# A change to a kernel

A Trainium2 kernel in Tile for eight cores. Each change is traced through the code before it is run; then its result is given, and at the end why.

## The inputs

From the reference program:

~~~python
kernel_name = 'mk_flamingo_gated_d1_seqx_r4_15c073'
~~~

The reference program's inputs, by name, type and shape, before any split over the cores:

~~~text
x: bfloat16 [4, 1024, 256]
ctx_1024: bfloat16 [4, 77, 256]
fside_1xSxS2_0: bfloat16 [1, 1024, 77]
g_xattn: bfloat16 [1]
g_ffn: bfloat16 [1]
L0_xattn_W1: bfloat16 [256, 256]
L0_xattn_b1: bfloat16 [256]
L0_xattn_W2: bfloat16 [256, 256]
L0_xattn_b2: bfloat16 [256]
L0_ffn_router_w: bfloat16 [256, 8]
L0_ffn_router_b: bfloat16 [8]
L0_ffn_w1: bfloat16 [8, 256, 2048]
L0_ffn_w2: bfloat16 [8, 1024, 256]
~~~

## The kernel

This version passes the check below.

~~~python
import concourse.bass as bass
from concourse import mybir, dve_ops
from concourse.libnrt import PhysicalAddress, get_dma_mask_from_physical, logical_to_physical_core_id
BF = mybir.dt.bfloat16
F32 = mybir.dt.float32
F16 = mybir.dt.float16
I16 = mybir.dt.int16
ALU = mybir.AluOpType
ACTF = mybir.ActivationFunctionType
AX = mybir.AxisListType
ENG = mybir.EngineType
BIG = 3.3895313892515355e38
GROUPS = [list(range(8))]
def input_shard_spec():
    return {
        "x": (("core_a", "core_b"), "hbm", None),
        "ctx_1024": (("core_a", "core_b"), None, None),
        "fside_1xSxS2_0": (None, "hbm", None),
    }
def kernel(tc, ins, outs):
    nc = tc.nc
    V, S, G, T = nc.vector, nc.scalar, nc.gpsimd, nc.tensor
    w1_d, w2_d = ins["L0_ffn_w1"], ins["L0_ffn_w2"]
    with tc.sbuf_pool(name="sb", bufs=1) as sb:
        def mk(name, shape, dt=F32, **k):
            return sb.tile(shape, dt, name=name, **k)
        fin = mk("fin", [128, 4, 256], BF)
        every = mk("every", [128, 8, 4, 256], BF)
        x2 = mk("x2", [128, 4, 256])
        x2n = mk("x2n", [128, 4, 256], BF)
        coef2 = mk("coef2", [128, 4])
        P = mk("P", [128, 4, 512], BF)
        PT = mk("PT", [128, 4, 4, 128], BF)
        yc = mk("yc", [128, 3 * 576], BF)
        idb = mk("idb", [128, 128], BF)
        ones = mk("ones", [128, 128], BF)
        gt = mk("gt", [128, 2])
        with tc.manual_schedule(engines={ENG.PE, ENG.DVE, ENG.Activation, ENG.Pool, ENG.SP}):
            body(tc, nc, V, S, G, T, ins, mk, sb, w1_d, w2_d, fin, x2, x2n, coef2, P, PT, yc, idb, ones, gt)
        ov = outs[0].rearrange("b (h p c) d -> p (b h) c d", h=2, c=4)
        with tc.collective(replica_groups=GROUPS, shared_outs=[every[:]], sems=4) as cc:
            for arm in tc.SwitchCoreId([ENG.Pool, ENG.SP, ENG.Activation], n=128):
                r = arm.logical % 8
                base = arm.logical - r
                phys = [logical_to_physical_core_id(base + q) for q in range(8)]
                if r != 0:
                    pa = PhysicalAddress.from_phys(phys[0], node_id=arm.pa.node_id)
                    mask = get_dma_mask_from_physical(phys[r], phys[0])
                    for c in range(4):
                        cc.remote_dma(every[:, r, c, :], fin[:, c, :], remote_sem=cc.sems[c], pid=pa.pnc, routing_id=pa.rid, dma_engine_mask=mask)
                else:
                    cc.wait_entry_barrier(synchronizes=[every[:]])
                    inc = sum(bin(get_dma_mask_from_physical(phys[q], phys[0])).count("1") for q in range(1, 8))
                    nc.scalar.dma_start(out=ov[:, 0], in_=fin[:])
                    for c in range(4):
                        cc.wait_inc(cc.sems[c], inc, acquire=[every[:, 1:8, c, :]])
                        eng = nc.sync if c % 2 == 0 else nc.scalar
                        eng.dma_start(out=ov[:, 1:8, c, :], in_=every[:, 1:8, c, :])
def body(tc, nc, V, S, G, T, ins, mk, sb, w1_d, w2_d, fin, x2, x2n, coef2, P, PT, yc, idb, ones, gt):
    x_d, ctx_d, mask_d = ins["x"], ins["ctx_1024"], ins["fside_1xSxS2_0"]
    cxx = mk("cxx", [77, 264], BF)
    W1 = mk("W1", [128, 2, 256], BF)
    W2 = mk("W2", [128, 2, 256], BF)
    x = mk("x", [128, 4, 256], BF)
    mask = mk("mask", [128, 4, 77], BF)
    brow = mk("brow", [1, 512], BF)
    Rw = mk("Rw", [128, 2, 8], BF)
    rowc = mk("rowc", [1, 10], BF)
    ctx = cxx[:, 0:256]
    S.preload_act_table_set("natural_log_exp_and_others")
    nc.sync.dma_start(out=ctx, in_=ctx_d[0])
    nc.scalar.dma_start(out=W1[:], in_=ins["L0_xattn_W1"].rearrange("(k p) d -> p k d", p=128))
    nc.sync.dma_start(out=W2[:], in_=ins["L0_xattn_W2"].rearrange("(k p) d -> p k d", p=128))
    nc.scalar.dma_start(out=x[:], in_=x_d[0].rearrange("(p c) d -> p c d", c=4))
    nc.sync.dma_start(out=brow[:, 0:256], in_=ins["L0_xattn_b1"].rearrange("(o e) -> o e", o=1))
    nc.sync.dma_start(out=brow[:, 256:512], in_=ins["L0_xattn_b2"].rearrange("(o e) -> o e", o=1))
    nc.scalar.dma_start(out=mask[:], in_=mask_d[0].rearrange("(p c) d -> p c d", c=4))
    nc.scalar.dma_start(out=Rw[:], in_=ins["L0_ffn_router_w"].rearrange("(k p) e -> p k e", p=128))
    zz = mk("zz", [128, 256], BF)
    xsb = mk("xsb", [128, 1536], BF)
    tri = mk("tri", [128, 128], BF)
    iot = mk("iot", [128, 512], F16)
    epsc = mk("epsc", [128, 1])
    segm = mk("segm", [128, 4, 8])
    ec = mk("ec", [128, 33], BF)
    V.memset(zz[:], 0.0)
    V.memset(ones[:], 1.0)
    V.memset(epsc[:], 1e-5)
    V.memset(segm[:], 1.0)
    V.memset(segm[:, :, 0:1], 0.0)
    V.memset(ec[:, 0:1], 0.0)
    V.memset(xsb[:, 1024:1536], 0.0)
    G.affine_select(out=idb[:], in_=ones[:], pattern=[[-1, 128]], compare_op=ALU.is_equal, fill=0.0, base=0, channel_multiplier=1)
    G.dma_start(out=rowc[:, 0:8], in_=ins["L0_ffn_router_b"].rearrange("(o e) -> o e", o=1))
    G.dma_start(out=rowc[:, 8:9], in_=ins["g_xattn"].rearrange("(o e) -> o e", o=1))
    G.dma_start(out=rowc[:, 9:10], in_=ins["g_ffn"].rearrange("(o e) -> o e", o=1))
    G.affine_select(out=tri[:], in_=ones[:], pattern=[[1, 128]], compare_op=ALU.is_gt, fill=0.0, base=0, channel_multiplier=-1)
    G.iota(iot[:], pattern=[[1, 512]], base=0, channel_multiplier=0, allow_small_or_imprecise_dtypes=True)
    w1 = [mk(f"w1_{e}", [128, 2, 2048], BF) for e in range(8)]
    w2 = [mk(f"w2_{e}", [128, 8, 256], BF) for e in range(8)]
    for e in range(8):
        nc.sync.dma_start(out=w1[e][:], in_=w1_d[e].rearrange("(k p) h -> p k h", p=128))
        nc.sync.dma_start(out=w2[e][:], in_=w2_d[e].rearrange("(f p) d -> p f d", p=128))
    with tc.psum_pool(name="psA", bufs=1) as pA:
        def pt(name):
            return pA.tile([128, 4, 128], BF, name=name, tag="t", bufs=2)
        def ptf(name):
            return pA.tile([128, 512], F32, name=name, tag="t", bufs=2)
        def pm(name):
            return pA.tile([128, 512], F32, name=name, tag="m", bufs=2)
        def mm(out, l, r, start=False, stop=True):
            T.matmul(out, l, r, start=start, stop=stop, skip_group_check=True)
        t_c = pt("t_c")
        m_h = pm("m_h")
        av = [pA.tile([128, 512], F32, name=f"av{c}") for c in range(4)]
        ex, cb, sm, tb = av[0][:, 272:274], av[0][:, 280:357], av[1][:, 272:320], av[2]
        def warm(n, dst=None):
            dst = av[3][:, 0:256] if dst is None else dst
            for _ in range(n):
                mm(dst, zz[:, 0:128], zz[:], start=True)
        warm(13)
        ctxT = mk("ctxT", [128, 2, 77], BF)
        W1T = mk("W1T", [128, 2, 256], BF)
        W2T = mk("W2T", [128, 2, 256], BF)
        for k in range(2):
            T.transpose(t_c[:, k, 0:77], cxx[:, k * 128:(k + 1) * 128], idb[0:77, 0:77])
        S.copy(ctxT[:], t_c[:, 0:2, 0:77])
        for W, WT, eng in ((W1, W1T, V.tensor_copy), (W2, W2T, S.copy)):
            t = pt("t_w")
            for k in range(2):
                for o in range(2):
                    T.transpose(t[:, k * 2 + o, :], W[:, o, k * 128:(k + 1) * 128], idb[:])
            eng(WT[:].rearrange("p k d -> p (k d)"), t[:].rearrange("p a b -> p (a b)"))
        warm(2)
        def split(name, m, scale=None):
            hi, lo = mk(name + "h", [128, 2, 77], BF), mk(name + "l", [128, 2, 77], BF)
            src = m[:, 0:154].rearrange("p (k n) -> p k n", k=2)
            if scale is None:
                S.copy(hi[:], src)
                V.tensor_tensor(lo[:], src, hi[:], ALU.subtract)
            else:
                S.activation(hi[:], src, ACTF.Copy, scale=scale)
                V.scalar_tensor_tensor(lo[:], src, scale, hi[:], ALU.mult, ALU.subtract)
            return hi, lo
        def part(m, w, r, start=False, stop=False):
            for o in range(2):
                for k in range(2):
                    mm(m[:, o * 77:(o + 1) * 77], w[:, k, o * 128:(o + 1) * 128], r[:, k, :], start=start and o == 0 and k == 0, stop=stop and k == 1)
        def bias(m, lo):
            for o in range(2):
                mm(m[:, o * 77:(o + 1) * 77], brow[0:1, lo + o * 128:lo + (o + 1) * 128], ones[0:1, 0:77], stop=False)
        part(m_h, W1T, ctxT, start=True)
        bias(m_h, 0)
        for o in range(2):
            for k in range(2):
                mm(ex[:, o:o + 1], W1T[:, k, o * 128:(o + 1) * 128], ones[:, 0:1], start=(k == 0 and o == 0), stop=(k == 1))
        hh, hl = split("h", m_h)
        nm1 = mk("nm1", [128, 2])
        W1f = mk("W1f", [128, 2, 256])
        W1h = mk("W1h", [128, 2, 256], BF)
        W1l = mk("W1l", [128, 2, 256], BF)
        S.activation(nm1[:], ex, ACTF.Copy, scale=-1.0 / 256)
        for o in range(2):
            G.tensor_scalar(W1f[:, o, :], W1[:, o, :], nm1[:, o:o + 1], None, ALU.add)
        xT = mk("xT", [128, 2, 4, 128], BF)
        bb = mk("bb", [128, 4, 128], BF)
        for j in range(4):
            mm(tb[:, j * 128:(j + 1) * 128], brow[0:1, j * 128:(j + 1) * 128], ones[0:1, :], start=True)
        tx = []
        for k in range(2):
            t = pt("t_x")
            for c in range(4):
                T.transpose(t[:, c, :], x[:, c, k * 128:(k + 1) * 128], idb[:])
            tx.append(t)
            if k == 0:
                m_kp = pm("m_kp")
                part(m_kp, W2T, hh, start=True)
                bias(m_kp, 256)
                part(m_kp, W2T, hl, stop=True)
        S.copy(bb[:].rearrange("p a b -> p (a b)"), tb[:])
        st = mk("st", [128, 4, 6])
        mv = mk("mv", [128, 4, 2])
        V.bn_stats(st[:, 0, :], x[:, 0, :])
        V.bn_stats(st[:, 1, :], x[:, 1, :])
        warm(1)
        kph, kpl = split("kp", m_kp, 1.0 / 16)
        for o in range(2):
            S.activation(W1h[:, o, :], W1[:, o, :], ACTF.Identity, bias=nm1[:, o:o + 1])
        V.tensor_copy(xT[:, 0], tx[0][:])
        m_u = pm("m_u")
        part(m_u, W2, kph, start=True)
        part(m_u, W2, kpl, stop=True)
        for o in range(2):
            mm(cb, bb[:, 2 + o, :], kph[:, o, :], start=(o == 0), stop=False)
        for o in range(2):
            mm(cb, bb[:, 2 + o, :], kpl[:, o, :], stop=False)
        mm(sm[:, 0:10], ones[0:1, :], rowc[:], start=True)
        for k in range(2):
            mm(sm[:, 16:24], ones[:], Rw[:, k, :], stop=(k == 1))
        warm(1)
        uh, ul = split("u", m_u)
        S.copy(xT[:, 1], tx[1][:])
        G.tensor_tensor(W1l[:], W1f[:], W1h[:], ALU.subtract)
        V.bn_stats(st[:, 2, :], x[:, 2, :])
        V.bn_stats(st[:, 3, :], x[:, 3, :])
        m_M = pm("m_M")
        for o in range(2):
            mm(cb, bb[:, o, :], uh[:, o, :], stop=False)
        part(m_M, W1h, uh, start=True)
        for o in range(2):
            mm(cb, bb[:, o, :], ul[:, o, :], stop=(o == 1))
        part(m_M, W1h, ul)
        part(m_M, W1l, uh, stop=True)
        lnv = mk("lnv", [128, 4])
        nrs = mk("nrs", [128, 4])
        std = mk("std", [128, 4, 1])
        for c in range(4):
            V.bn_aggr(mv[:, c, :], st[:, c, :])
        S.activation(lnv[:], mv[:, :, 1], ACTF.Ln, bias=epsc[:])
        S.activation(std[:, :, 0], lnv[:], ACTF.Exp, scale=0.5)
        ms = mk("ms", [128, 4, 77])
        mc = mk("mc", [128, 4, 77])
        G.tensor_tensor(ms[:], mask[:], std[:].to_broadcast([128, 4, 77]), ALU.mult)
        warm(2)
        mh, ml = split("M", m_M)
        S.activation(nrs[:], lnv[:], ACTF.Exp, scale=-0.5)
        for c in range(4):
            V.scalar_tensor_tensor(mc[:, c, :], cb, std[:, c, :], ms[:, c, :], ALU.mult, ALU.add)
        V.tensor_scalar(nrs[:], nrs[:], -1.0, None, ALU.mult)
        sps = pm("m_s")
        spv = sps[:, 0:308].rearrange("p (c n) -> p c n", c=4)
        for c in range(4):
            for k in range(2):
                mm(spv[:, c, :], xT[:, k, c, :], mh[:, k, :], start=(k == 0 and c == 0), stop=False)
        for c in range(4):
            for k in range(2):
                mm(spv[:, c, :], xT[:, k, c, :], ml[:, k, :], stop=(k == 1))
        Rp = mk("Rp", [128, 2, 8])
        Rh = mk("Rh", [128, 2, 8], BF)
        Rl = mk("Rl", [128, 2, 8], BF)
        crl = mk("crl", [77, 8], BF)
        rbs = mk("rbs", [128, 1, 8])
        gq = mk("gq", [128, 2])
        sc = mk("sc", [128, 4, 77])
        nmx = mk("nmx", [128, 4])
        pe = mk("pe", [128, 4, 77])
        ssum = mk("ssum", [128, 4])
        for c in range(4):
            V.custom_op(dve_ops.TENSOR_TENSOR_REDUCE_ADD_MIN, out=sc[:, c, :], in0=spv[:, c, :], in1=mc[:, c, :],
                        s0=BIG, s1=nrs[:, c:c + 1], accum_out=nmx[:, c:c + 1])
            S.activation(pe[:, c, :], sc[:, c, :], ACTF.Exp, scale=-1.0, bias=nmx[:, c:c + 1], accum_out=ssum[:, c:c + 1])
        for k in range(2):
            V.scalar_tensor_tensor(Rp[:, k, :], sm[:, 16:24], -1.0 / 256, Rw[:, k, :], ALU.mult, ALU.add)
        V.tensor_scalar(gq[:], sm[:, 8:10], 40.0, -40.0, ALU.min, ALU.max)
        V.tensor_copy(Rh[:], Rp[:])
        V.tensor_copy(rbs[:, 0, :], sm[:, 0:8])
        V.tensor_tensor(Rl[:], Rp[:], Rh[:], ALU.subtract)
        S.activation(gq[:], gq[:], ACTF.Exp, scale=-2.0)
        for c in range(4):
            mm(av[c][:, 0:256], idb[:], x[:, c, :], start=True, stop=False)
        cr = ptf("cr")
        for k in range(2):
            mm(cr[0:77, 0:8], ctxT[:, k, :], Rh[:, k, :], start=(k == 0), stop=False)
            mm(cr[0:77, 0:8], ctxT[:, k, :], Rl[:, k, :], stop=(k == 1))
        zt = pm("m_z")
        zv = zt[:, 0:32].rearrange("p (c e) -> p c e", c=4)
        for c in range(4):
            for k in range(2):
                mm(zv[:, c, :], xT[:, k, c, :], Rh[:, k, :], start=(k == 0 and c == 0), stop=False)
                mm(zv[:, c, :], xT[:, k, c, :], Rl[:, k, :], stop=False)
        S.copy(cxx[:, 256:264], cr[0:77, 0:8])
        rcs = mk("rcs", [128, 4, 1])
        rg = mk("rg", [128, 4, 1])
        V.reciprocal(rcs[:, :, 0], ssum[:])
        V.tensor_scalar(gt[:], gq[:], 1.0, None, ALU.add)
        V.tensor_scalar(gq[:], gq[:], -1.0, 1.0, ALU.mult, ALU.add)
        V.reciprocal(gt[:], gt[:])
        V.tensor_tensor(gt[:], gt[:], gq[:], ALU.mult)
        V.tensor_tensor(crl[:], cr[0:77, 0:8], cxx[:, 256:264], ALU.subtract)
        ph = mk("ph", [128, 4, 77], BF)
        pl = mk("pl", [128, 4, 77], BF)
        phT = mk("phT", [77, 4, 128], BF)
        plT = mk("plT", [77, 4, 128], BF)
        th, tl = pt("t_h"), pt("t_l")
        for q in range(2):
            cs = slice(2 * q, 2 * q + 2)
            V.scalar_tensor_tensor(ph[:, cs, :], pe[:, cs, :], gt[:, 0:1], rcs[:, cs, :].to_broadcast([128, 2, 77]), ALU.mult, ALU.mult)
            if q == 0:
                V.tensor_scalar(rg[:, :, 0], rcs[:, :, 0], gt[:, 0:1], None, ALU.mult)
            for c in range(2 * q, 2 * q + 2):
                V.scalar_tensor_tensor(pl[:, c, :], pe[:, c, :], rg[:, c, :], ph[:, c, :], ALU.mult, ALU.subtract)
            for c in range(2 * q, 2 * q + 2):
                T.transpose(th[0:77, c, :], ph[:, c, :], idb[:])
            S.copy(phT[:, cs, :], th[0:77, cs, :])
            for c in range(2 * q, 2 * q + 2):
                T.transpose(tl[0:77, c, :], pl[:, c, :], idb[:])
            if q == 0:
                S.copy(plT[:, cs, :], tl[0:77, cs, :])
            else:
                V.tensor_copy(plT[:, cs, :], tl[0:77, cs, :])
        st2 = mk("st2", [128, 4, 6])
        mv2 = mk("mv2", [128, 4, 2])
        for c in range(4):
            mm(av[c][:, 0:256], phT[:, c, :], cxx[:, 0:256], stop=False)
            mm(av[c][:, 0:256], plT[:, c, :], cxx[:, 0:256])
            mm(zv[:, c, :], phT[:, c, :], cxx[:, 256:264], stop=False)
            mm(zv[:, c, :], plT[:, c, :], cxx[:, 256:264], stop=False)
            mm(zv[:, c, :], phT[:, c, :], crl[:])
            V.bn_stats(st2[:, c, :], av[c][:, 0:256])
        for c in range(4):
            V.bn_aggr(mv2[:, c, :], st2[:, c, :])
        rs2 = mk("rs2", [128, 4, 1])
        nmr = mk("nmr", [128, 4])
        S.activation(rs2[:, :, 0], mv2[:, :, 1], ACTF.Ln, bias=epsc[:])
        S.activation(rs2[:, :, 0], rs2[:, :, 0], ACTF.Exp, scale=-0.5)
        dmy = ptf("dmy")
        warm(12, dmy[:, 0:256])
        lg = mk("lg", [128, 4, 8])
        lm = mk("lm", [128, 4, 1])
        eq = mk("eq", [128, 4, 8])
        cu = mk("cu", [128, 4, 8])
        oh = mk("oh", [128, 8, 4], BF)
        ge = mk("ge", [128, 4, 8])
        gs = mk("gs", [128, 4])
        V.tensor_tensor(lg[:], zv, rs2[:].to_broadcast([128, 4, 8]), ALU.mult)
        V.scalar_tensor_tensor(nmr[:], mv2[:, :, 0], -1.0, rs2[:, :, 0], ALU.mult, ALU.mult)
        V.tensor_tensor(lg[:], lg[:], rbs[:].to_broadcast([128, 4, 8]), ALU.add)
        V.tensor_reduce(out=lm[:, :, 0], in_=lg[:], axis=AX.X, op=ALU.max)
        for c in range(4):
            S.activation(x2n[:, c, :], av[c][:, 0:256], ACTF.Identity, bias=nmr[:, c:c + 1], scale=rs2[:, c, :])
        V.tensor_tensor(eq[:], lg[:], lm[:].to_broadcast([128, 4, 8]), ALU.is_equal)
        V.tensor_tensor_scan(cu[:].rearrange("p c e -> p (c e)"), segm[:].rearrange("p c e -> p (c e)"), eq[:].rearrange("p c e -> p (c e)"), 0.0, ALU.mult, ALU.add)
        V.scalar_tensor_tensor(oh[:].rearrange("p e c -> p c e"), cu[:], 1.0, eq[:], ALU.is_equal, ALU.mult)
        ohf = oh[:].rearrange("p e c -> p (e c)")
        V.tensor_tensor_scan(ec[:, 1:33], ones[:, 0:32], ohf, 0.0, ALU.mult, ALU.add)
        V.tensor_tensor(ge[:], lg[:], lm[:].to_broadcast([128, 4, 8]), ALU.subtract)
        cnt = ptf("cnt")
        mm(cnt[:, 0:32], tri[:], ohf, start=True, stop=False)
        mm(cnt[:, 0:32], ones[:], ec[:, 0:32])
        mm(cnt[:, 64:97], ones[:], ec[:])
        warm(3, dmy[:, 0:256])
        slo = mk("slo", [128, 8, 4])
        slot = mk("slot", [128, 4])
        V.tensor_tensor(slo[:], cnt[:, 0:32].rearrange("p (e c) -> p e c", e=8), oh[:], ALU.mult)
        V.tensor_reduce(out=slot[:], in_=slo[:].rearrange("p e c -> p c e"), axis=AX.X, op=ALU.add)
        for c in range(4):
            V.tensor_scalar(P[:, c, :], iot[:], slot[:, c:c + 1], None, ALU.is_equal)
        bss = mk("bss", [1, 36])
        S.copy(bss[:, 0:33], cnt[0:1, 64:97])
        S.activation(ge[:], ge[:], ACTF.Exp)
        for c in range(4):
            S.copy(x2[:, c, :], av[c][:, 0:256])
        S.preload_act_table_set("silu_and_others")
        io = mk("io", [1, 24], I16)
        nn = mk("nn", [1, 8])
        big = mk("big", [1, 1], mybir.dt.int32)
        b4 = bss[:].rearrange("p (e c) -> p e c", c=4)
        G.tensor_tensor(nn[:], b4[:, 1:9, 0], b4[:, 0:8, 0], ALU.subtract)
        G.tensor_scalar(io[:, 16:24], nn[:], 1.0, None, ALU.max)
        V.tensor_reduce(out=big[:], in_=nn[:], axis=AX.X, op=ALU.max)
        G.tensor_copy(io[:, 0:8], b4[:, 0:8, 0])
        G.tensor_scalar(io[:, 8:16], b4[:, 0:8, 0], 511.0, None, ALU.min)
    def regs(eng, nm, lo):
        r = [eng.alloc_register(f"{nm}{i}") for i in range(8)]
        eng.load(r, io[0:1, lo:lo + 8])
        return r
    def shp(eng, nr, base, second):
        sr = [eng.shape_register(base + i) for i in range(8)]
        for i in range(0, 8, 4):
            eng.move_shape(sr[i:i + 4], [[(1, nr[j])] + second for j in range(i, i + 4)])
        return sr
    why = "prefix sums of 512 one-hot tokens lie in range"
    xr = [mk(f"xr{e}", [128, 2, 512], BF) for e in range(8)]
    with tc.psum_pool(name="psB", bufs=1, reuse_waits="tile") as pB:
        xs = pB.tile([128, 2, 512], F32, name="xs")
        for k in range(2):
            for c in range(4):
                T.matmul(xs[:, k, :], x2n[:, c, k * 128:(k + 1) * 128], P[:, c, :], start=(c == 0), stop=(c == 3), skip_group_check=True)
        S.copy(xsb[:, 0:512], xs[:, 0, :])
        S.copy(xsb[:, 512:768], xs[:, 1, 0:256])
        V.tensor_copy(xsb[:, 768:1024], xs[:, 1, 256:512])
    nT = regs(T, "nT", 16)
    nS = regs(S, "nS", 16)
    nV = regs(V, "nV", 16)
    oC = regs(V, "oC", 8)
    oV = regs(V, "oV", 0)
    shT = shp(T, nT, 0, [])
    shV = shp(V, nV, 0, [])
    shV2 = shp(V, nV, 8, [(512, 2)])
    shV3 = shp(V, nV, 16, [(576, 2)])
    oC = [nc.s_assert_within(V.snap(r), 0, 511, skip_runtime_bounds_check_because=why) for r in oC]
    oV = [nc.s_assert_within(V.snap(r), 0, 512, skip_runtime_bounds_check_because=why) for r in oV]
    nbig = nc.values_load(big[0:1, 0:1], engines=[ENG.PE, ENG.DVE, ENG.Activation], min_val=0, max_val=512, skip_runtime_bounds_check_because=why)
    semx = [tc.alloc_semaphore(f"semx{e}") for e in range(8)]
    semy = tc.alloc_semaphore("semy")
    def fetch(e):
        with tc.tile_critical(done={(semx[e], 1): [xsb, xr[e]]}):
            V.custom_op(
                dve_ops.TENSOR_SCALAR_MUL_SAT,
                out=xr[e][:].shape_from_register(shV2[e]),
                in0=xsb[:, bass.ds(oC[e], 1024)].rearrange("p (k n) -> p k n", k=2).shape_from_register(shV2[e]),
                s0=1.0, s1=1.0, imm2=BIG,
            ).then_inc(semx[e], 1)
    def store(e, y, sh, n):
        with tc.tile_critical(done={(semy, 1): [y, yc]}):
            V.custom_op(
                dve_ops.TENSOR_SCALAR_MUL_SAT,
                out=yc[:, bass.ds(oV[e], 1152)].rearrange("p (k n) -> p k n", k=2)[:, :, 0:n].shape_from_register(shV3[e]),
                in0=y[:].shape_from_register(sh[e]),
                s0=1.0, s1=1.0, imm2=BIG,
            ).then_inc(semy, 1)
    def experts(F, cap):
        tg = f"{cap}"
        yb = 2
        with tc.psum_pool(name="psC" + tg, bufs=1, reuse_waits="tile") as pC:
            shS = shp(S, nS, 0, [] if F == 1 else [(cap, F)])
            shY = shV2 if F == 1 else shp(V, nV, 24, [(cap, 2)])
            nu = 8 // F
            units = [(e, f) for e in range(8) for f in range(nu)]
            hs, yt = {}, {}
            def first(u):
                e, fu = units[u]
                sh = shT[e]
                a = pC.tile([128, F, cap], F32, name="a" + tg, tag="ag", bufs=8 - 4 // F)
                g = pC.tile([128, F, cap], F32, name="g" + tg, tag="ag", bufs=8 - 4 // F)
                for dst, base in ((a, 0), (g, 1024)):
                    for j in range(F):
                        col = base + (fu * F + j) * 128
                        for k in range(2):
                            T.matmul(dst[:, j, :].shape_from_register(sh), w1[e][:, k, col:col + 128], xr[e][:, k, 0:cap].shape_from_register(sh), start=(k == 0), stop=(k == 1))
                sl = sb.tile([128, F, cap], BF, name="sl" + tg, tag="sl", bufs=3)
                h = sb.tile([128, F, cap], BF, name="h" + tg, tag="h", bufs=3)
                q = (lambda t: t[:, 0, :]) if F == 1 else (lambda t: t[:])
                S.activation(q(sl).shape_from_register(shS[e]), q(a).shape_from_register(shS[e]), ACTF.Silu)
                for j in range(F):
                    V.custom_op(dve_ops.TENSOR_MUL_SAT, out=h[:, j, :].shape_from_register(shV[e]), in0=g[:, j, :].shape_from_register(shV[e]),
                                in1=sl[:, j, :].shape_from_register(shV[e]), s0=BIG, s1=-BIG)
                hs[u] = h
            def second(u):
                e, fu = units[u]
                sh = shT[e]
                if fu == 0:
                    yt[e] = pC.tile([128, 2, cap], F32, name="y" + tg, tag="y", bufs=2)
                y = yt[e]
                for j in range(F):
                    for dk in range(2):
                        f = fu * F + j
                        T.matmul(y[:, dk, :].shape_from_register(sh), w2[e][:, f, dk * 128:(dk + 1) * 128], hs[u][:, j, :].shape_from_register(sh),
                                 start=(f == 0 and (dk == 0 or F == 1)), stop=(f == 7), skip_group_check=True)
                if fu == nu - 1:
                    store(e, y, shY, cap)
            fetch(0)
            LA = 2
            N = len(units)
            for u in range(N + LA):
                if u < N:
                    first(u)
                    if units[u][1] == 0 and units[u][0] < 7:
                        fetch(units[u][0] + 1)
                if u >= LA:
                    second(u - LA)
                if u in (2 * nu + 2, 3 * nu + 2, 4 * nu + 2, 5 * nu + 2):
                    b = (u - 2 * nu - 2) // nu
                    t = pC.tile([128, 4, 128], BF, name="ptp" + tg, tag="ag", bufs=8 - 4 // F)
                    for c in range(4):
                        T.transpose(t[:, c, :], P[:, c, b * 128:(b + 1) * 128], idb[:])
                    V.tensor_copy(PT[:, b], t[:])
    with tc.If(nbig > 256) as cond:
        experts(1, 512)
    with cond.Else():
        experts(2, 256)
    V.tensor_reduce(out=gs[:], in_=ge[:], axis=AX.X, op=ALU.add)
    V.reciprocal(coef2[:], gs[:])
    V.tensor_scalar(coef2[:], coef2[:], gt[:, 1:2], None, ALU.mult)
    with tc.psum_pool(name="psD", bufs=1, reuse_waits="tile") as pD:
        ys = mk("ys", [128, 4, 256], BF)
        yT = [pD.tile([128, 2, 256], BF, name=f"yT{q}") for q in range(2)]
        for b in range(4):
            for dk in range(2):
                T.transpose(yT[b // 2][:, b % 2, dk * 128:(dk + 1) * 128], yc[:, dk * 576 + b * 128:dk * 576 + (b + 1) * 128], idb[:])
        S.copy(ys[:, 0:2, :], yT[0][:])
        V.tensor_copy(ys[:, 2:4, :], yT[1][:])
        for c in range(4):
            o = pD.tile([128, 256], F32, name="o", tag="o", bufs=4)
            for b in range(4):
                T.matmul(o[:], PT[:, b, c, :], ys[:, b, :], start=(b == 0), stop=(b == 3))
            V.scalar_tensor_tensor(fin[:, c, :], o[:], coef2[:, c:c + 1], x2[:, c, :], ALU.mult, ALU.add)
~~~

## The check

Each version is built for the chip and then run in the instruction-level simulator with its race detector on. The run must end, and the outputs must be finite and agree with the reference within bounds. A version can fail by a data race, a semaphore race, a deadlock, NaN or inf, wrong values, a read of memory that it has not written, or a refusal by the build. The simulator fills memory that was never written with NaN and refuses most reads of bytes that still belong to an earlier tile. Tile gives a tile its slot at its first write; tiles of one tag take their slots in the order in which the code first writes them, while other ready work may be reordered; a deadlock over slots is found when the kernel is built.

## Change 1, to the kernel above

~~~diff
--- before.py
+++ after.py
@@ -76,8 +76,9 @@
     nc.sync.dma_start(out=brow[:, 256:512], in_=ins["L0_xattn_b2"].rearrange("(o e) -> o e", o=1))
     nc.scalar.dma_start(out=mask[:], in_=mask_d[0].rearrange("(p c) d -> p c d", c=4))
     nc.scalar.dma_start(out=Rw[:], in_=ins["L0_ffn_router_w"].rearrange("(k p) e -> p k e", p=128))
+    consts = {e: {v: e.to_reg(v) for v in vs} for e, vs in ((T, (1,)), (S, (1, 2, 256)), (V, (1, 2, 256, 512, 576)))}
     zz = mk("zz", [128, 256], BF)
-    xsb = mk("xsb", [128, 1536], BF)
+    xsb = mk("xsb", [128, 3 * 576], BF)
     tri = mk("tri", [128, 128], BF)
     iot = mk("iot", [128, 512], F16)
     epsc = mk("epsc", [128, 1])
@@ -89,7 +90,8 @@
     V.memset(segm[:], 1.0)
     V.memset(segm[:, :, 0:1], 0.0)
     V.memset(ec[:, 0:1], 0.0)
-    V.memset(xsb[:, 1024:1536], 0.0)
+    V.memset(xsb[:, 512:576], 0.0)
+    V.memset(xsb[:, 1088:1728], 0.0)
     G.affine_select(out=idb[:], in_=ones[:], pattern=[[-1, 128]], compare_op=ALU.is_equal, fill=0.0, base=0, channel_multiplier=1)
     G.dma_start(out=rowc[:, 0:8], in_=ins["L0_ffn_router_b"].rearrange("(o e) -> o e", o=1))
     G.dma_start(out=rowc[:, 8:9], in_=ins["g_xattn"].rearrange("(o e) -> o e", o=1))
@@ -154,14 +156,18 @@
         for o in range(2):
             for k in range(2):
                 mm(ex[:, o:o + 1], W1T[:, k, o * 128:(o + 1) * 128], ones[:, 0:1], start=(k == 0 and o == 0), stop=(k == 1))
+        st = mk("st", [128, 4, 6])
+        mv = mk("mv", [128, 4, 2])
+        V.bn_stats(st[:, 0, :], x[:, 0, :])
         hh, hl = split("h", m_h)
         nm1 = mk("nm1", [128, 2])
-        W1f = mk("W1f", [128, 2, 256])
         W1h = mk("W1h", [128, 2, 256], BF)
         W1l = mk("W1l", [128, 2, 256], BF)
         S.activation(nm1[:], ex, ACTF.Copy, scale=-1.0 / 256)
         for o in range(2):
-            G.tensor_scalar(W1f[:, o, :], W1[:, o, :], nm1[:, o:o + 1], None, ALU.add)
+            S.activation(W1h[:, o, :], W1[:, o, :], ACTF.Identity, bias=nm1[:, o:o + 1])
+        def w1lo(o):
+            V.scalar_tensor_tensor(W1l[:, o, :], W1[:, o, :], nm1[:, o:o + 1], W1h[:, o, :], ALU.add, ALU.subtract)
         xT = mk("xT", [128, 2, 4, 128], BF)
         bb = mk("bb", [128, 4, 128], BF)
         for j in range(4):
@@ -177,56 +183,49 @@
                 part(m_kp, W2T, hh, start=True)
                 bias(m_kp, 256)
                 part(m_kp, W2T, hl, stop=True)
-        S.copy(bb[:].rearrange("p a b -> p (a b)"), tb[:])
-        st = mk("st", [128, 4, 6])
-        mv = mk("mv", [128, 4, 2])
-        V.bn_stats(st[:, 0, :], x[:, 0, :])
-        V.bn_stats(st[:, 1, :], x[:, 1, :])
-        warm(1)
+        for c in range(1, 4):
+            V.bn_stats(st[:, c, :], x[:, c, :])
+        warm(2)
         kph, kpl = split("kp", m_kp, 1.0 / 16)
-        for o in range(2):
-            S.activation(W1h[:, o, :], W1[:, o, :], ACTF.Identity, bias=nm1[:, o:o + 1])
-        V.tensor_copy(xT[:, 0], tx[0][:])
+        S.copy(xT[:, 0], tx[0][:])
+        for c in range(4):
+            V.bn_aggr(mv[:, c, :], st[:, c, :])
+        w1lo(0)
         m_u = pm("m_u")
         part(m_u, W2, kph, start=True)
         part(m_u, W2, kpl, stop=True)
-        for o in range(2):
-            mm(cb, bb[:, 2 + o, :], kph[:, o, :], start=(o == 0), stop=False)
-        for o in range(2):
-            mm(cb, bb[:, 2 + o, :], kpl[:, o, :], stop=False)
         mm(sm[:, 0:10], ones[0:1, :], rowc[:], start=True)
         for k in range(2):
             mm(sm[:, 16:24], ones[:], Rw[:, k, :], stop=(k == 1))
-        warm(1)
+        warm(2)
         uh, ul = split("u", m_u)
-        S.copy(xT[:, 1], tx[1][:])
-        G.tensor_tensor(W1l[:], W1f[:], W1h[:], ALU.subtract)
-        V.bn_stats(st[:, 2, :], x[:, 2, :])
-        V.bn_stats(st[:, 3, :], x[:, 3, :])
+        w1lo(1)
+        V.tensor_copy(xT[:, 1], tx[1][:])
+        S.copy(bb[:].rearrange("p a b -> p (a b)"), tb[:])
         m_M = pm("m_M")
-        for o in range(2):
-            mm(cb, bb[:, o, :], uh[:, o, :], stop=False)
         part(m_M, W1h, uh, start=True)
-        for o in range(2):
-            mm(cb, bb[:, o, :], ul[:, o, :], stop=(o == 1))
         part(m_M, W1h, ul)
         part(m_M, W1l, uh, stop=True)
+        terms = [(bb[:, 2 + o, :], t_[:, o, :]) for t_ in (kph, kpl) for o in range(2)]
+        terms += [(bb[:, o, :], t_[:, o, :]) for t_ in (uh, ul) for o in range(2)]
+        for i, (l, r) in enumerate(terms):
+            mm(cb, l, r, start=(i == 0), stop=(i == 7))
         lnv = mk("lnv", [128, 4])
         nrs = mk("nrs", [128, 4])
         std = mk("std", [128, 4, 1])
-        for c in range(4):
-            V.bn_aggr(mv[:, c, :], st[:, c, :])
+        mh, ml = split("M", m_M)
         S.activation(lnv[:], mv[:, :, 1], ACTF.Ln, bias=epsc[:])
         S.activation(std[:, :, 0], lnv[:], ACTF.Exp, scale=0.5)
+        S.activation(nrs[:], lnv[:], ACTF.Exp, scale=-0.5)
+        smb = mk("smb", [128, 32])
+        S.copy(smb[:, 0:10], sm[:, 0:10])
+        S.copy(smb[:, 16:24], sm[:, 16:24])
         ms = mk("ms", [128, 4, 77])
         mc = mk("mc", [128, 4, 77])
         G.tensor_tensor(ms[:], mask[:], std[:].to_broadcast([128, 4, 77]), ALU.mult)
-        warm(2)
-        mh, ml = split("M", m_M)
-        S.activation(nrs[:], lnv[:], ACTF.Exp, scale=-0.5)
+        G.tensor_scalar(nrs[:], nrs[:], -1.0, None, ALU.mult)
         for c in range(4):
             V.scalar_tensor_tensor(mc[:, c, :], cb, std[:, c, :], ms[:, c, :], ALU.mult, ALU.add)
-        V.tensor_scalar(nrs[:], nrs[:], -1.0, None, ALU.mult)
         sps = pm("m_s")
         spv = sps[:, 0:308].rearrange("p (c n) -> p c n", c=4)
         for c in range(4):
@@ -239,49 +238,54 @@
         Rh = mk("Rh", [128, 2, 8], BF)
         Rl = mk("Rl", [128, 2, 8], BF)
         crl = mk("crl", [77, 8], BF)
-        rbs = mk("rbs", [128, 1, 8])
         gq = mk("gq", [128, 2])
         sc = mk("sc", [128, 4, 77])
         nmx = mk("nmx", [128, 4])
         pe = mk("pe", [128, 4, 77])
         ssum = mk("ssum", [128, 4])
+        rbs = smb[:, 0:8].rearrange("p (o e) -> p o e", o=1)
+        G.tensor_scalar(gq[:], smb[:, 8:10], 40.0, -40.0, ALU.min, ALU.max)
+        G.tensor_scalar(smb[:, 16:24], smb[:, 16:24], -1.0 / 256, None, ALU.mult)
+        for k in range(2):
+            G.tensor_tensor(Rp[:, k, :], smb[:, 16:24], Rw[:, k, :], ALU.add)
+        G.tensor_copy(Rh[:], Rp[:])
+        G.tensor_tensor(Rl[:], Rp[:], Rh[:], ALU.subtract)
+        S.activation(gq[:], gq[:], ACTF.Exp, scale=-2.0)
         for c in range(4):
             V.custom_op(dve_ops.TENSOR_TENSOR_REDUCE_ADD_MIN, out=sc[:, c, :], in0=spv[:, c, :], in1=mc[:, c, :],
                         s0=BIG, s1=nrs[:, c:c + 1], accum_out=nmx[:, c:c + 1])
-            S.activation(pe[:, c, :], sc[:, c, :], ACTF.Exp, scale=-1.0, bias=nmx[:, c:c + 1], accum_out=ssum[:, c:c + 1])
-        for k in range(2):
-            V.scalar_tensor_tensor(Rp[:, k, :], sm[:, 16:24], -1.0 / 256, Rw[:, k, :], ALU.mult, ALU.add)
-        V.tensor_scalar(gq[:], sm[:, 8:10], 40.0, -40.0, ALU.min, ALU.max)
-        V.tensor_copy(Rh[:], Rp[:])
-        V.tensor_copy(rbs[:, 0, :], sm[:, 0:8])
-        V.tensor_tensor(Rl[:], Rp[:], Rh[:], ALU.subtract)
-        S.activation(gq[:], gq[:], ACTF.Exp, scale=-2.0)
-        for c in range(4):
-            mm(av[c][:, 0:256], idb[:], x[:, c, :], start=True, stop=False)
         cr = ptf("cr")
         for k in range(2):
             mm(cr[0:77, 0:8], ctxT[:, k, :], Rh[:, k, :], start=(k == 0), stop=False)
             mm(cr[0:77, 0:8], ctxT[:, k, :], Rl[:, k, :], stop=(k == 1))
+        for c in range(4):
+            S.activation(pe[:, c, :], sc[:, c, :], ACTF.Exp, scale=-1.0, bias=nmx[:, c:c + 1], accum_out=ssum[:, c:c + 1])
+            if c == 0:
+                S.copy(cxx[:, 256:264], cr[0:77, 0:8])
+        V.tensor_tensor(crl[:], cr[0:77, 0:8], cxx[:, 256:264], ALU.subtract)
+        warm(6)
+        for c in range(4):
+            mm(av[c][:, 0:256], idb[:], x[:, c, :], start=True, stop=False)
         zt = pm("m_z")
         zv = zt[:, 0:32].rearrange("p (c e) -> p c e", c=4)
         for c in range(4):
             for k in range(2):
                 mm(zv[:, c, :], xT[:, k, c, :], Rh[:, k, :], start=(k == 0 and c == 0), stop=False)
                 mm(zv[:, c, :], xT[:, k, c, :], Rl[:, k, :], stop=False)
-        S.copy(cxx[:, 256:264], cr[0:77, 0:8])
         rcs = mk("rcs", [128, 4, 1])
         rg = mk("rg", [128, 4, 1])
-        V.reciprocal(rcs[:, :, 0], ssum[:])
         V.tensor_scalar(gt[:], gq[:], 1.0, None, ALU.add)
         V.tensor_scalar(gq[:], gq[:], -1.0, 1.0, ALU.mult, ALU.add)
         V.reciprocal(gt[:], gt[:])
         V.tensor_tensor(gt[:], gt[:], gq[:], ALU.mult)
-        V.tensor_tensor(crl[:], cr[0:77, 0:8], cxx[:, 256:264], ALU.subtract)
+        V.reciprocal(rcs[:, :, 0], ssum[:])
         ph = mk("ph", [128, 4, 77], BF)
         pl = mk("pl", [128, 4, 77], BF)
         phT = mk("phT", [77, 4, 128], BF)
         plT = mk("plT", [77, 4, 128], BF)
         th, tl = pt("t_h"), pt("t_l")
+        dmz = pm("dmz")
+        warm(6, dmz[:, 0:256])
         for q in range(2):
             cs = slice(2 * q, 2 * q + 2)
             V.scalar_tensor_tensor(ph[:, cs, :], pe[:, cs, :], gt[:, 0:1], rcs[:, cs, :].to_broadcast([128, 2, 77]), ALU.mult, ALU.mult)
@@ -324,7 +328,7 @@
         gs = mk("gs", [128, 4])
         V.tensor_tensor(lg[:], zv, rs2[:].to_broadcast([128, 4, 8]), ALU.mult)
         V.scalar_tensor_tensor(nmr[:], mv2[:, :, 0], -1.0, rs2[:, :, 0], ALU.mult, ALU.mult)
-        V.tensor_tensor(lg[:], lg[:], rbs[:].to_broadcast([128, 4, 8]), ALU.add)
+        V.tensor_tensor(lg[:], lg[:], rbs.to_broadcast([128, 4, 8]), ALU.add)
         V.tensor_reduce(out=lm[:, :, 0], in_=lg[:], axis=AX.X, op=ALU.max)
         for c in range(4):
             S.activation(x2n[:, c, :], av[c][:, 0:256], ACTF.Identity, bias=nmr[:, c:c + 1], scale=rs2[:, c, :])
@@ -339,56 +343,52 @@
         mm(cnt[:, 0:32], ones[:], ec[:, 0:32])
         mm(cnt[:, 64:97], ones[:], ec[:])
         warm(3, dmy[:, 0:256])
+        bss = mk("bss", [1, 36])
+        nn = mk("nn", [1, 8])
+        big = mk("big", [1, 1], mybir.dt.int32)
+        b4 = bss[:].rearrange("p (e c) -> p e c", c=4)
+        S.copy(bss[:, 0:33], cnt[0:1, 64:97])
+        G.tensor_tensor(nn[:], b4[:, 1:9, 0], b4[:, 0:8, 0], ALU.subtract)
         slo = mk("slo", [128, 8, 4])
         slot = mk("slot", [128, 4])
         V.tensor_tensor(slo[:], cnt[:, 0:32].rearrange("p (e c) -> p e c", e=8), oh[:], ALU.mult)
         V.tensor_reduce(out=slot[:], in_=slo[:].rearrange("p e c -> p c e"), axis=AX.X, op=ALU.add)
         for c in range(4):
             V.tensor_scalar(P[:, c, :], iot[:], slot[:, c:c + 1], None, ALU.is_equal)
-        bss = mk("bss", [1, 36])
-        S.copy(bss[:, 0:33], cnt[0:1, 64:97])
+            if c == 2:
+                V.tensor_reduce(out=big[:], in_=nn[:], axis=AX.X, op=ALU.max)
         S.activation(ge[:], ge[:], ACTF.Exp)
-        for c in range(4):
-            S.copy(x2[:, c, :], av[c][:, 0:256])
         S.preload_act_table_set("silu_and_others")
         io = mk("io", [1, 24], I16)
-        nn = mk("nn", [1, 8])
-        big = mk("big", [1, 1], mybir.dt.int32)
-        b4 = bss[:].rearrange("p (e c) -> p e c", c=4)
-        G.tensor_tensor(nn[:], b4[:, 1:9, 0], b4[:, 0:8, 0], ALU.subtract)
         G.tensor_scalar(io[:, 16:24], nn[:], 1.0, None, ALU.max)
-        V.tensor_reduce(out=big[:], in_=nn[:], axis=AX.X, op=ALU.max)
         G.tensor_copy(io[:, 0:8], b4[:, 0:8, 0])
-        G.tensor_scalar(io[:, 8:16], b4[:, 0:8, 0], 511.0, None, ALU.min)
+        for k in range(2):
+            xs = pm(f"xs{k}")
+            for c in range(4):
+                mm(xs[:], x2n[:, c, k * 128:(k + 1) * 128], P[:, c, :], start=(c == 0), stop=(c == 3))
+            S.copy(xsb[:, k * 576:k * 576 + 512], xs[:])
+            for c in range(k, k + 1 + 2 * k):
+                S.copy(x2[:, c, :], av[c][:, 0:256])
+        warm(10, dmy[:, 0:256])
     def regs(eng, nm, lo):
         r = [eng.alloc_register(f"{nm}{i}") for i in range(8)]
         eng.load(r, io[0:1, lo:lo + 8])
         return r
-    def shp(eng, nr, base, second):
+    def shp(eng, nr, base, stride=None):
+        cv = consts[eng]
         sr = [eng.shape_register(base + i) for i in range(8)]
         for i in range(0, 8, 4):
-            eng.move_shape(sr[i:i + 4], [[(1, nr[j])] + second for j in range(i, i + 4)])
+            eng.move_shape(sr[i:i + 4], [[(cv[1], nr[j])] + ([(cv[stride], cv[2])] if stride else []) for j in range(i, i + 4)])
         return sr
     why = "prefix sums of 512 one-hot tokens lie in range"
-    xr = [mk(f"xr{e}", [128, 2, 512], BF) for e in range(8)]
-    with tc.psum_pool(name="psB", bufs=1, reuse_waits="tile") as pB:
-        xs = pB.tile([128, 2, 512], F32, name="xs")
-        for k in range(2):
-            for c in range(4):
-                T.matmul(xs[:, k, :], x2n[:, c, k * 128:(k + 1) * 128], P[:, c, :], start=(c == 0), stop=(c == 3), skip_group_check=True)
-        S.copy(xsb[:, 0:512], xs[:, 0, :])
-        S.copy(xsb[:, 512:768], xs[:, 1, 0:256])
-        V.tensor_copy(xsb[:, 768:1024], xs[:, 1, 256:512])
+    xr = [mk(f"xr{e}", [128, 2, 576], BF) for e in range(8)]
     nT = regs(T, "nT", 16)
     nS = regs(S, "nS", 16)
     nV = regs(V, "nV", 16)
-    oC = regs(V, "oC", 8)
     oV = regs(V, "oV", 0)
-    shT = shp(T, nT, 0, [])
-    shV = shp(V, nV, 0, [])
-    shV2 = shp(V, nV, 8, [(512, 2)])
-    shV3 = shp(V, nV, 16, [(576, 2)])
-    oC = [nc.s_assert_within(V.snap(r), 0, 511, skip_runtime_bounds_check_because=why) for r in oC]
+    shT = shp(T, nT, 0)
+    shV = shp(V, nV, 0)
+    shV3 = shp(V, nV, 8, 576)
     oV = [nc.s_assert_within(V.snap(r), 0, 512, skip_runtime_bounds_check_because=why) for r in oV]
     nbig = nc.values_load(big[0:1, 0:1], engines=[ENG.PE, ENG.DVE, ENG.Activation], min_val=0, max_val=512, skip_runtime_bounds_check_because=why)
     semx = [tc.alloc_semaphore(f"semx{e}") for e in range(8)]
@@ -397,8 +397,8 @@
         with tc.tile_critical(done={(semx[e], 1): [xsb, xr[e]]}):
             V.custom_op(
                 dve_ops.TENSOR_SCALAR_MUL_SAT,
-                out=xr[e][:].shape_from_register(shV2[e]),
-                in0=xsb[:, bass.ds(oC[e], 1024)].rearrange("p (k n) -> p k n", k=2).shape_from_register(shV2[e]),
+                out=xr[e][:].shape_from_register(shV3[e]),
+                in0=xsb[:, bass.ds(oV[e], 1152)].rearrange("p (k n) -> p k n", k=2).shape_from_register(shV3[e]),
                 s0=1.0, s1=1.0, imm2=BIG,
             ).then_inc(semx[e], 1)
     def store(e, y, sh, n):
@@ -413,8 +413,8 @@
         tg = f"{cap}"
         yb = 2
         with tc.psum_pool(name="psC" + tg, bufs=1, reuse_waits="tile") as pC:
-            shS = shp(S, nS, 0, [] if F == 1 else [(cap, F)])
-            shY = shV2 if F == 1 else shp(V, nV, 24, [(cap, 2)])
+            shS = shp(S, nS, 0, None if F == 1 else cap)
+            shY = shp(V, nV, 16, cap)
             nu = 8 // F
             units = [(e, f) for e in range(8) for f in range(nu)]
             hs, yt = {}, {}
~~~

### Trace

1. Hunks in order.
 - `consts` adds per-engine registers from `to_reg`.
 - `xsb` grows to 1728 columns, with memsets on 512:576 and 1088:1728.
 - `st`, `mv` and the first `bn_stats` move up. `W1f` goes; `W1l` is now made on Vector by `w1lo`.
 - The bias copy `bb` (from `tb` = `av[2]`) moves later, and the `cb` matmuls become one `terms` list.
 - `smb` copies `sm` (in `av[1]`) to SBUF; GpSimd makes `gq`, `Rp`, `Rh`, `Rl` and negates `nrs`.
 - `cr` moves ahead of the `pe` activations; `warm(6)` on `av[3]` and a new tag-"m" tile `dmz` appear.
 - `bss`, `nn` and `big` move up; `io[:, 8:16]` is dropped.
 - `psB` goes; `xs0`, `xs1` join tag "m" in `psA`.
 - `xr` becomes 2x576, `oC` and `shV2` go, `shp` takes a stride, and `fetch` uses `oV` and `shV3`.

2. Does a tag starve? Under `manual_schedule` the question is whether a new tile's first write stands before the last access of the tile whose slot it takes.
 - Tag "m", two slots: m_h(0), m_kp(1), m_u(0), m_M(1), m_s(0), m_z(1), dmz(0), then xs0 and xs1.
 - m_u follows `split("h")`; m_M follows `split("kp")`; m_s follows `split("u")`; m_z follows `split("M")`.
 - dmz follows the four custom ops that read `spv`. Only PE touches dmz. m_z is last read by `V.tensor_tensor(lg[:], zv, ...)`, well before xs0. Every predecessor's last access is above the new first write.

3. Tag "t": t_c(0), t_w(1), t_w(0), t_x(1), t_x(0), cr(1), t_h(0), t_l(1), dmy, cnt.
 - cr needs tx[0], read by `S.copy(xT[:, 0], tx[0][:])`, above. t_h needs tx[1], read by `V.tensor_copy(xT[:, 1], ...)`, above.
 - t_l needs cr, read by `S.copy(cxx[:, 256:264], ...)` and by the `crl` subtract. Both now stand above `th, tl`.
 - dmy stays live to `warm(10, ...)`, with no later "t" tile after cnt. No slot cycle; bank total is 2+2+4 = 8.

4. Cross-engine cycles around the softmax.
 - Vector runs custom ops 0..3, then `crl`. Scalar runs `gq` Exp, pe0, the cxx copy, pe1..pe3. PE runs sps, cr, warm, av.
 - `crl` waits for the cxx copy, which waits for cr and pe0. cr waits for `Rh`, `Rl` from GpSimd, which wait for `smb`, copied by Scalar much earlier. pe0 waits for custom op 0, earlier on Vector. Each edge points up the page.

5. Are the accumulation bits intact? The PSUM page says a first matmul clears bits over its whole bank, not data.
 - cb is `av[0][:, 280:357]`. In `terms`, i=0 has start=True and i=1..7 accumulate, so two terms each of kph, kpl, uh, ul are summed: the same eight products as before.
 - `ex` shares that bank, but its group is finished and nm1 has consumed it. The `av[0][:, 0:256]` identity start comes after the `mc` reads of cb, in code order on the same tile.
 - sm: the 0:10 matmul starts and clears the bank; 16:24 at k=0 overwrites and k=1 adds. The bank's next start is the identity matmul, after the smb copies.
 - tb: only the four starts write `av[2]` before the later `bb` copy; warm writes `av[3]` alone. The late `warm(6)` precedes the identity start of `av[3]`, so the residual x is not overwritten.

6. Operands of moved work. GpSimd may not touch PSUM, per the Trainium skill's PSUM page.
 - The new GpSimd lines read smb, Rw, Rp, Rh, nrs and bss, all SBUF.
 - smb columns written are 0:10 and 16:24; columns read are 0:8, 8:10 and 16:24. Columns 10:16 stay NaN but are never read.
 - `Rp` = Rw + smb·(−1/256) equals the old expression up to rounding.
 - `W1l` = (W1 + nm1) − W1h, with W1h written by Scalar above both `w1lo` calls. `w1lo(1)` precedes the W1l matmuls in m_M.
 - The GpSimd chain is elementwise per partition, so no core reads another core's partitions.

7. Statistics: st rows 0, then 1..3, are filled before `bn_aggr`; mv is complete before `lnv`. nrs gets Exp, then the GpSimd negation, then use as `s1`. Sign unchanged.

8. Routing counts. bss has 33 written columns; b4[:, 1:9, 0] reads 4..32 and b4[:, 0:8, 0] reads 0..28, all written. `big` is reduced from nn at c == 2, after nn is issued. io 0:8 and 16:24 are written; the remaining `regs` calls load only lo=16 and lo=0, and no line loads 8:16.

9. xs loop. k=0: four matmuls, copy to xsb 0:512, then x2 for range(0, 1), i.e. c=0. k=1: copy to 576:1088, x2 for range(1, 4), i.e. c=1,2,3. All four x2 rows are filled. Each xs is 512 fp32, one bank. `ge` Exp stays before the silu preload.

10. fetch bounds. xsb is written in 0:512, 512:576, 576:1088 and 1088:1728, so no gap.
 - Window: oV at most 512, plus 1152 = 1664, within 1728.
 - First expert, oV=0, n=60: k=0 reads 0:60, k=1 reads 576:636. Middle, oV=250, n=70: 250:320 and 826:896. Empty last, oV=512, n=1: 512 and 1088, both memset zero.
 - The old clamp to 511 is therefore not needed. Output xr rows step 576, matching `[128, 2, 576]`; the matmuls read 0:cap with cap at most 512.

11. Shape registers. `shp` without stride gives (1, n); with stride, (stride, 2).
 - shV3 uses V's 576 and 2. shY uses 512 or 256 with 2, both in V's tuple. shS with F=2 uses 256 and 2, in S's tuple. T uses only 1.
 - Bases on V are 0, 8, 16, each eight wide, disjoint; previously up to 31. y steps cap, as shY says.
 - Could `move_shape` refuse registers as steps? It already took registers as counts. Its treatment of a register step, and how long a `to_reg` register lives, is not in the printed lines.
 - Vector's register load: nV 8 + oV 8 + 5 constants, against nV, oC and oV (24) before.

12. Space: xr adds 8·256 = 2048 bytes, xsb 384, smb 128; W1f frees 2048. Growth is about half a KiB.

13. PSUM hand-over: psC follows psA directly. Its tiles wait per tile, and the late readers of av (`x2` copies) and of xs are traced accesses of psA tiles. tile_critical in `fetch` names xsb and xr, so its order against the two Scalar writes of xsb is tracked.

14. Weighing: no failing line was found. The riskiest new access is `fetch` reading xsb at `oV` up to 512, closed by the two memsets and the 1664-column bound. What remains open is builder behaviour for register steps in `move_shape`. The forecast is a pass.

Verdict before the run: it passes the check (chance of passing: 85 in 100).

### Result

The version passed the check.

## Why change 1 passed

A near version deadlocked:

~~~text
concourse.bass_interp.DeadlockException: Deadlock detected!
Tile t_l_453 (needed by I-468, InstMatmult from kernel.py::296) is waiting for a slot of tag 't' of pool 'psA' (bufs=2); all of that tag's slots are held by cr_418, t_h_452.
If the tiles on a line above must be live at the same time, raise bufs= for their tag or give some of them another tag.
Core 0, ins I-469, InstMatmult from kernel.py::296 deadlocked waiting for instruction I-468, InstMatmult from kernel.py::296 to start in instruction I-469
Core 0, ins I-470, InstTensorCopy from kernel.py::298 deadlocked waiting for instruction I-468, InstMatmult from kernel.py::296 to complete in instruction I-470
[cut]
~~~

From that version to this one:

~~~diff
--- before.py
+++ after.py
@@ -219,5 +219,6 @@
         S.activation(nrs[:], lnv[:], ACTF.Exp, scale=-0.5)
         smb = mk("smb", [128, 32])
-        S.copy(smb[:, 0:24], sm[:, 0:24])
+        S.copy(smb[:, 0:10], sm[:, 0:10])
+        S.copy(smb[:, 16:24], sm[:, 16:24])
         ms = mk("ms", [128, 4, 77])
         mc = mk("mc", [128, 4, 77])
@@ -254,12 +255,16 @@
             V.custom_op(dve_ops.TENSOR_TENSOR_REDUCE_ADD_MIN, out=sc[:, c, :], in0=spv[:, c, :], in1=mc[:, c, :],
                         s0=BIG, s1=nrs[:, c:c + 1], accum_out=nmx[:, c:c + 1])
-            S.activation(pe[:, c, :], sc[:, c, :], ACTF.Exp, scale=-1.0, bias=nmx[:, c:c + 1], accum_out=ssum[:, c:c + 1])
-        warm(6)
-        for c in range(4):
-            mm(av[c][:, 0:256], idb[:], x[:, c, :], start=True, stop=False)
         cr = ptf("cr")
         for k in range(2):
             mm(cr[0:77, 0:8], ctxT[:, k, :], Rh[:, k, :], start=(k == 0), stop=False)
             mm(cr[0:77, 0:8], ctxT[:, k, :], Rl[:, k, :], stop=(k == 1))
+        for c in range(4):
+            S.activation(pe[:, c, :], sc[:, c, :], ACTF.Exp, scale=-1.0, bias=nmx[:, c:c + 1], accum_out=ssum[:, c:c + 1])
+            if c == 0:
+                S.copy(cxx[:, 256:264], cr[0:77, 0:8])
+        V.tensor_tensor(crl[:], cr[0:77, 0:8], cxx[:, 256:264], ALU.subtract)
+        warm(6)
+        for c in range(4):
+            mm(av[c][:, 0:256], idb[:], x[:, c, :], start=True, stop=False)
         zt = pm("m_z")
         zv = zt[:, 0:32].rearrange("p (c e) -> p c e", c=4)
@@ -268,5 +273,4 @@
                 mm(zv[:, c, :], xT[:, k, c, :], Rh[:, k, :], start=(k == 0 and c == 0), stop=False)
                 mm(zv[:, c, :], xT[:, k, c, :], Rl[:, k, :], stop=False)
-        S.copy(cxx[:, 256:264], cr[0:77, 0:8])
         rcs = mk("rcs", [128, 4, 1])
         rg = mk("rg", [128, 4, 1])
@@ -299,5 +303,4 @@
             else:
                 V.tensor_copy(plT[:, cs, :], tl[0:77, cs, :])
-        V.tensor_tensor(crl[:], cr[0:77, 0:8], cxx[:, 256:264], ALU.subtract)
         st2 = mk("st2", [128, 4, 6])
         mv2 = mk("mv2", [128, 4, 2])
~~~

The pass turns on the two slots of tag "t" in `psA`. In the run order of first writes, `cr` and `t_h` hold both slots when `t_l` is first written, so `cr` must be finished by then. Its two readers are `S.copy(cxx[:, 256:264], cr[0:77, 0:8])` and the `crl` subtract. Both now stand above `th, tl = pt("t_h"), pt("t_l")`, so `t_l` gets `cr`'s slot.

In the near version the line `V.tensor_tensor(crl[:], cr[0:77, 0:8], cxx[:, 256:264], ALU.subtract)` stood after the `q` loop. Vector reached it only after `V.tensor_copy(plT[:, cs, :], tl[0:77, cs, :])`, which needs `t_l`; `t_l` needed the slot that `cr` kept until that subtract. The message shows this: `t_l_453` waits for a slot, "held by cr_418, t_h_452", and I-470, an InstTensorCopy, waits for I-468. By the line numbers of the second diff, kernel.py::298 is the `q == 0` copy on Scalar, `S.copy(plT[:, cs, :], tl[0:77, cs, :])`; Vector's own copy, on line 300, needs later transposes into the same `t_l`, and the subtract, on line 301, stands behind it. The two slots come from the code's `bufs=2` and the holders from the message; a slot is held until its tile's last access because Tile's release of a tile depends on all of the tile's accessors. Tile found the cycle, so no program existed. The kernel before the change also had `crl` above `th, tl`. The second diff also splits the `smb` copy, which in the near version read columns 10:16 of `sm`, written by no line; by the check's rule on unwritten memory that is a separate fault, and the message does not concern it.

The trace in hindsight. The forecast was right, and step 3 decided it: `t_l` needs `cr`, and both readers of `cr` stand above `th, tl`. The near version's message confirms that dependence. Step 4 supports it by showing that the earlier `crl` closes no new cycle.

Step 10 is false in "the matmuls read 0:cap": each matmul slices `0:cap` but takes its count from `shape_from_register(sh)`, so it reads n columns, the n that `fetch` wrote. The bounds in that step, 1664 within 1728, recount correctly.

Steps 11 and 13 rested on builder behaviour not printed: register strides in `move_shape`, and the tracking by `tile_critical` and `reuse_waits`. The pass settles both for the build and, on the paths that were run, for the simulator. A chip was not run.

To carry over. When a reader of a PSUM tile is moved within a tag of two slots under `manual_schedule`, check that each of the tile's accesses stands, on its engine's queue, before any instruction that needs the later tile taking its slot.
